# A change to a kernel

A Trainium2 kernel in raw Bass. Each change is traced through the code before it is run; then its result is given, and at the end why.

## The inputs

From the reference program:

~~~python
kernel_name = 'mk_gnn_ffn_d1_gnn_r8_eb9bb8'
~~~

The reference program's inputs, by name, type and shape:

~~~text
x: float32 [6250, 256]
src: int32 [100000]
dst: int32 [100000]
edge_weight: float32 [100000]
L0_gnn_Wq1: float32 [256, 256]
L0_gnn_bq1: float32 [256]
L0_gnn_Wk1: float32 [256, 256]
L0_gnn_bk1: float32 [256]
L0_gnn_Wv1: float32 [256, 256]
L0_gnn_bv1: float32 [256]
L0_gnn_We1: float32 [1, 256]
L0_gnn_Wskip1: float32 [256, 256]
L0_gnn_bskip1: float32 [256]
L0_gnn_Wbeta1: float32 [768, 1]
L0_gnn_Wq2: float32 [256, 256]
L0_gnn_bq2: float32 [256]
L0_gnn_Wk2: float32 [256, 256]
L0_gnn_bk2: float32 [256]
L0_gnn_Wv2: float32 [256, 256]
L0_gnn_bv2: float32 [256]
L0_gnn_We2: float32 [1, 256]
L0_gnn_Wskip2: float32 [256, 256]
L0_gnn_bskip2: float32 [256]
L0_gnn_Wbeta2: float32 [768, 1]
L0_ffn_gate_w: float32 [256, 8]
L0_ffn_gate_b: float32 [8]
L0_ffn_w1: float32 [8, 256, 1024]
L0_ffn_b1: float32 [8, 1024]
L0_ffn_w2: float32 [8, 1024, 256]
L0_ffn_b2: float32 [8, 256]
~~~

## The kernel

This version passes the check below. Parts that the changes do not touch are left out, as marked.

~~~python
from contextlib import ExitStack
import numpy as np
import concourse.bass as bass
from concourse import mybir
F32 = mybir.dt.float32
I32 = mybir.dt.int32
ALU = mybir.AluOpType
ACT = mybir.ActivationFunctionType
AX = mybir.AxisListType.X
ds = bass.ds
P = 128
NODES, EDGES, D, HEADS = 6250, 100000, 256, 8
HD = D // HEADS
LAYERS = 3
J = 4
SE = P * J
SUPER = -(-EDGES // SE)
# ... lines 18 to 27 stand in the diff
QX = 2 * D + HEADS
BIG = 1e30
HUGE = 1e38
SCALE = float(HD) ** -0.5
FAR = 1 << 20
START = 1
EXPERTS, FF = 8, 1024
CAP = max(1, -(-5 * NODES // (4 * EXPERTS)))
# ... lines 36 to 48 stand in the diff
    def wait(self):
        self.eng.wait_ge(self.sem, self.base + self.n)
    def link(self, ins):
        self.inc(ins)
        self.wait()
KB = 13
KACT = 4
SEMAPHORES = ""
def build(nc, a, out):
    dram = lambda name, shape, dt=F32: nc.dram_tensor(name, shape, dt, kind="Internal").ap()
# ... lines 59 to 66 stand in the diff
    y_dram = dram("y_dram", (EXPERTS * 2 * HALF, D))
    with ExitStack() as ctx:
        def sb(name, shape, dt=F32):
            return ctx.enter_context(nc.sbuf_tensor("s_" + name, shape, dt))
# ... lines 71 to 74 left out
        psQ = pb("psQ", [P, 4, 512])
        psG = pb("psG", [P, 512])
# ... lines 77 to 83 stand in the diff
        iota_c = sb("iota_c", [P, 1])
        ident = sb("ident", [P, P])
        tri = sb("tri", [P, P])
        ones = sb("ones", [P, P])
        selA = sb("selA", [PB, HEADS])
# ... lines 89 to 119 stand in the diff
        lhs2 = sb("lhs2", [HEADS, U, HEADS])
        ccol = sb("ccol", [PB, 1])
        gd = sb("gd", [PB, 1])
# ... lines 123 to 134 stand in the diff
        rden = sb("rden", [P, 2, HEADS])
        tew = sb("tew", [P, 2, HEADS])
# ... lines 137 to 139 left out
        stats = sb("stats", [P, 2, 6])
        mv = sb("mv", [P, 2, 2])
# ... lines 142 to 148 stand in the diff
            n = int(np.prod(shape))
            assert at + n <= room, (at, n)
            names = " ".join(f"d{i}" for i in range(len(shape)))
            flat = of[:, at:at + n]
            if dt is not None:
                flat = flat.bitcast(dt)
            if len(shape) == 1:
                return flat, at + n
            return flat.rearrange(f"p ({names}) -> p {names}",
                                  **{f"d{i}": x for i, x in enumerate(shape)}), at + n
# ... lines 159 to 163 left out
        ewF, o = view(o, 2, SE)
        dloc, o = view(o, 2, SE)
        res2, o = view(o, 2, SE + 1)
# ... lines 167 to 187 stand in the diff
        qxb, o = view(o, 2, QX)
        qprod, o = view(o, D)
# ... lines 190 to 202 left out
        kv_in = [[sem(f"kv_in_{r}_{i}") for i in range(U)] for r in range(2)]
        q_in = [sem(f"q_in_{i}") for i in range(U)]
# ... lines 205 to 207 left out
        hb_in = [sem(f"hb_in_{i}") for i in range(2)]
        pst = [sem(f"proj_stored_{i}") for i in range(2)]
# ... lines 210 to 234 stand in the diff
        NGATE = NBLK * EXPERTS
        o = 0
        hm, o = view(o, FF // P, 2 * HALF, of=accT, room=ACCN)
# ... lines 238 to 243 left out
        run, o = view(o, NBLK, EXPERTS, of=accT, room=ACCN)
# ... lines 245 to 248 left out
        base, o = view(o, NBLK, of=accT, room=ACCN)
# ... lines 250 to 263 left out
        xsc, _ = view(o, EU, D)
        yb, _ = view(o1, CT, D)
# ... lines 266 to 537 left out
        def _(sp):
            sp.dma_start(lastI[0:KH, :], a["last"].to_broadcast([KH, SUPER - 1])).then_inc(s["last_in"], 16)
            sp.wait_ge(s["steps_ready"], 1)
            for g in range(2):
                for h in range(HEADS):
                    sp.dma_start(res_dram[g * KH * HEADS + h:(g + 1) * KH * HEADS:HEADS, :],
                                 res2[0:KH, g, :]).then_inc(s["setup_st"], 16)
                for i in range(3):
                    sp.dma_start(meta_dram[i:i + 1, g * KH:(g + 1) * KH].rearrange("a k -> k a"),
# ... lines 547 to 553 stand in the diff
            sp.wait_ge(s["setup_st"], 2 * (HEADS + 3) * 16 + 16)
# ... lines 555 to 563 left out
            with sp.Fori(0, LAYERS) as l:
# ... lines 565 to 568 left out
                sp.dma_start(bias_bc[:, :], a["bcat"][ds(l, 1), :].to_broadcast([P, 4 * D])).then_inc(s["w_in"], 16)
                sp.dma_start(we_bc[:, :], a["we"][ds(l, 1), :].to_broadcast([P, D])).then_inc(s["w_in"], 16)
# ... lines 571 to 573 left out
                with sp.Fori(0, PAIRS) as m:
                    for r in range(2):
                        sp.wait_ge(s["tr_done"], l * NBLK + m * 2 + r + 1)
                        sp.dma_start(hb[:, r, :], h_dram[ds((m * 2 + r) * P, P), :]).then_inc(hb_in[r], 16)
# ... lines 578 to 595 stand in the diff
                with sp.Fori(0, LOOPS) as m:
                    for r in range(EU):
                        sp.wait_ge(s["hout_ready"], l * PAIRS + m * EU + r + 1)
                        sp.dma_start(xr[:, r, :, :], qx_dram[ds((m * EU + r) * 2 * P, 2 * P), 0:D]
                                     .rearrange("(n p) d -> p n d", n=2)).then_inc(xr_in[r], 16)
# ... lines 601 to 611 stand in the diff
            pool.iota(part_i[:, 1:3], [[KH, 2]], base=0, channel_multiplier=1).then_inc(s["iotas"], 1)
            pool.iota(sel_i[0:PB, 0:HEADS], [[-1, HEADS]], base=0, channel_multiplier=1).then_inc(s["iotas"], 1)
            pool.iota(sel_i[0:PB, HEADS:HEADS + U], [[-HEADS, U]], base=0, channel_multiplier=1
                      ).then_inc(s["iotas"], 1)
            pool.iota(sel_i[0:HEADS, HEADS + U:], [[0, U], [1, HEADS]], base=0, channel_multiplier=-1
# ... lines 617 to 629 stand in the diff
                    pool.indirect_dma_start(dst[0:KH, g, :], None, a[name],
                                            bass.IndirectOffsetOnAxis(ap=tI[0:KH, g:g + 1], axis=0)
# ... lines 632 to 637 left out
            with pool.Fori(0, LAYERS) as l:
# ... lines 639 to 643 left out
                pool.memset(accT[:, :], 0.0).then_inc(s["acc_zero"], 1)
                with pool.Fori(0, PAIRS) as m:
                    for r in range(2):
                        pool.wait_ge(s["pout"], l * NBLK + m * 2 + r + 1)
                        pool.dma_start(kv_dram[ds((m * 2 + r) * P, P), :], kvb[:, r, :]).then_inc(pst[r], 16)
                        pool.dma_start(qx_dram[ds((m * 2 + r) * P, P), :], qxb[:, r, :]).then_inc(pst[r], 16)
# ... lines 650 to 670 stand in the diff
                        pool.wait_ge(s["hout_ready"], l * PAIRS + m * EU + r + 1 + EU)
# ... lines 672 to 675 left out
        def _(act):
# ... lines 677 to 681 left out
            act.wait_ge(s["zero_st"], ZERO_DMAS * 16)
            with act.Fori(0, LAYERS) as l:
                with act.Fori(0, PAIRS) as m:
                    for r in range(2):
                        gi = l * NBLK + m * 2 + r
                        act.wait_ge(s["tr_done"], gi + 1 + 2)
# ... lines 688 to 734 stand in the diff
                        act.wait_ge(s["z_ready"], l * PAIRS + m * EU + r + 1)
                        act.activation(ez[:, :], zc[:, :], ACT.Exp, scale=-1.0).then_inc(s["z_exp"], 1)
            moe_act(act)
        @block.tensor
        def _(pe):
            pe.wait_ge(s["steps_ready"], 1)
            for g in range(2):
                for i, arr in enumerate((srcF, dloc, ewF)):
                    bank = (psQ[:, 0, :], psQ[:, 1, :], psQ[:, 2, :], psQ[:, 3, :], psG[:, :], psA[:, :])[3 * g + i]
                    for j in range(J):
                        last = pe.transpose(bank[:, j * P:j * P + KH], arr[0:KH, g, j:SE:J], ident[0:KH, 0:KH])
                    last.then_inc(s["setup_t"], 1)
            pe.wait_ge(s["setup_done"], 1)
            with pe.Fori(0, LAYERS) as l:
                pe.wait_ge(s["w_in"], (l + 1) * (7 * 16))
                held(pe)
                with pe.Fori(0, PAIRS) as m:
                    for r in range(2):
                        gi = l * NBLK + m * 2 + r
                        pe.wait_ge(hb_in[r], (l * PAIRS + m + 1) * 16)
                        pe.wait_ge(s["hT_done"], gi + START)
                        for c in range(2):
                            last = pe.transpose(psG[:, c * P:(c + 1) * P], hb[:, r, c * P:(c + 1) * P], ident[:, :])
                        last.then_inc(s["tr_done"], 1)
                        pe.wait_ge(s["hT_done"], gi + 1 + START)
                        pe.wait_ge(s["ev_done"], gi + 1)
                        for half in range(2):
                            for c in range(2):
                                last = pe.matmul(psQ[:, 2 * r + half, :], hT[:, r, c, :],
# ... lines 764 to 833 stand in the diff
        def _(dve):
            setup = Chain(dve, s["setup_chain"])
# ... lines 836 to 887 left out
            r_first, r_last, r_blk, cont, whole, t0, t1, t2, t3, crs = [x[0:HEADS, :] for x in row]
# ... lines 889 to 896 stand in the diff
            dve.tensor_scalar(dn8[:, :], cont, 1.0, BIG, ALU.subtract, ALU.mult)
            dve.tensor_scalar(dd8[:, :], whole, 1.0, BIG, ALU.subtract, ALU.mult)
# ... lines 899 to 907 left out
            def layer_norm(x, y, it, free, n_free):
                ln.at(it)
                for n in range(2):
                    last = dve.bn_stats(stats[:, n, :], x[:, n, :])
# ... lines 912 to 930 left out
            with dve.Fori(0, LAYERS) as l:
# ... lines 932 to 936 left out
                def project(m, first):
                    for r in range(2):
# ... lines 939 to 944 left out
                        dve.tensor_tensor(qxb[:, r, 0:2 * D], psQ[:, 2 * r + 1, :], bias_bc[:, 2 * D:],
                                          ALU.add).then_inc(s["ev_done"], 1)
                        dve.wait_ge(s["ev_done"], gi + 1 + 2)
                        pc.link(dve.tensor_tensor(qprod, qxb[:, r, D:2 * D], we_bc[:, :], ALU.mult))
                        dve.tensor_reduce(qxb[:, r, 2 * D:QX], qprod.rearrange("p (h d) -> p h d", h=HEADS),
                                          AX, ALU.add).then_inc(s["pout"], 1)
# ... lines 951 to 971 stand in the diff
                    cb.at(bn.g)
                    dve.wait_ge(s["res_in"], (bn.g + 1) * 16)
                    dve.wait_ge(s["at_done"], bn.g + 1)
# ... lines 975 to 988 stand in the diff
                                                   ALU.add, ALU.max))
                    cb.inc(dve.tensor_tensor_scan(M[:, ::-1], res[:, SE:0:-1], F2[:, ::-1], -BIG,
                                                  ALU.add, ALU.max))
                    cb.wait()
                    dve.sem_inc(s["scanned"], 1)
# ... lines 994 to 1048 stand in the diff
                ep = Chain(dve, s["ep_chain"], 12)
                with dve.Fori(0, LOOPS) as m:
                    for r in range(EU):
                        it = l * PAIRS + m * EU + r
# ... lines 1053 to 1059 stand in the diff
                        ep.inc(dve.tensor_tensor(tew[:, :, :], two[:, :, :, HD + 1], rden[:, :, :], ALU.mult))
                        ep.link(dve.tensor_tensor(split(ov), two[:, :, :, 0:HD], bc(rden[:, :, :]), ALU.mult))
# ... lines 1062 to 1067 left out
                        dve.tensor_reduce(zc[:, :], q1, AX, ALU.add).then_inc(s["z_ready"], 1)
# ... lines 1069 to 1114 left out
~~~

## The check

Each version is built for the chip and then run in the instruction-level simulator with its race detector on. The run must end, and the outputs must be finite and agree with the reference within bounds. A version can fail by a data race, a semaphore race, a deadlock, NaN or inf, wrong values, a read of memory that it has not written, or a refusal by the build. The simulator fills memory that was never written with NaN and refuses most reads of bytes that still belong to an earlier tile.

## Change 1, to the kernel above

~~~diff
--- before.py
+++ after.py
@@ -18,10 +18,13 @@
 NBLK = 50
 REAL_BLK = -(-NODES // P)
 NPAD = NBLK * P
-U = 4
+U = 5
 STEPS = -(-(SUPER + REAL_BLK - 1) // U) * U
 NB = STEPS // U
-KH = STEPS // 2
+RS = 2 * U
+LAG = 7
+KH = -(-STEPS // 2)
+SLOTS = 2 * KH
 PB = U * HEADS
 AW = HD + 2
 QW = D + HEADS
@@ -36,13 +39,12 @@
 CAPP = 1024
 CT = CAPP // P
 HALF = 489
-assert NB % 2 == 1 and NBLK % 10 == 0 and 2 * HALF >= CAP and STEPS % 2 == 0
+assert NB % 2 == 1 and NBLK % 10 == 0 and 2 * HALF >= CAP
 class Chain:
     def __init__(self, eng, sem, per=None, start=0):
         self.eng, self.sem, self.per, self.start, self.base, self.n = eng, sem, per, start, start, 0
-    def at(self, iteration):
-        assert self.n in (0, self.per), (self.n, self.per)
-        self.base, self.n = iteration * self.per + self.start, 0
+    def at(self, iteration, done=0):
+        self.base, self.n = iteration * self.per + self.start, done
     def inc(self, ins):
         self.n += 1
         ins.then_inc(self.sem, 1)
@@ -59,8 +61,8 @@
     h_dram = dram("h_dram", (NPAD, D))
     kv_dram = dram("kv_dram", (NPAD, 2 * D))
     qx_dram = dram("qx_dram", (NPAD, QX))
-    res_dram = dram("res_dram", (STEPS * HEADS, SE + 1))
-    meta_dram = dram("meta_dram", (4, STEPS))
+    res_dram = dram("res_dram", (SLOTS * HEADS, SE + 1))
+    meta_dram = dram("meta_dram", (4, SLOTS))
     x2_dram = dram("x2_dram", (NPAD, D))
     xn_dram = dram("xn_dram", (NPAD, D))
     slots_dram = dram("slots_dram", (EXPERTS * CAPP, D))
@@ -77,7 +79,6 @@
         psA = pb("psA", [P, 512])
         psT = pb("psT", [P, 512])
         psB = pb("psB", [P, 512])
-        iota_i = sb("iota_i", [P, SUPER], I32)
         part_i = sb("part_i", [P, 4], I32)
         sel_i = sb("sel_i", [P, HEADS + U + U * HEADS], I32)
         iota_r = sb("iota_r", [P, P])
@@ -89,31 +90,29 @@
         selB = sb("selB", [PB, U])
         selD = sb("selD", [HEADS, U, HEADS])
         e8 = sb("e8", [P, EXPERTS])
-        srcI = sb("srcI", [P, STEPS, J], I32)
-        ndl = sb("ndl", [P, STEPS, J])
-        ewT = sb("ewT", [P, STEPS, J])
-        dn8 = sb("dn8", [HEADS, STEPS])
-        dd8 = sb("dd8", [HEADS, STEPS])
-        blkI = sb("blkI", [1, STEPS], I32)
+        srcI = sb("srcI", [P, SLOTS, J], I32)
+        ndl = sb("ndl", [P, SLOTS, J])
+        ewT = sb("ewT", [P, SLOTS, J])
+        dn8 = sb("dn8", [HEADS, SLOTS])
+        dd8 = sb("dd8", [HEADS, SLOTS])
+        blkI = sb("blkI", [1, SLOTS], I32)
         crossc = sb("crossc", [PB, NB])
         accT = sb("acc", [P, NBLK * HEADS * AW])
         acc = accT[:, :].rearrange("p (b h w) -> p b h w", b=NBLK, h=HEADS)
+        accF = accT[:, :].rearrange("p (b w) -> p b w", b=NBLK)
         RING = 2 * U * J * 2 * D
         ringT = sb("ring", [P, RING])
         kv = ringT[:, :].rearrange("p (r s j w) -> p r s j w", r=2, s=U, j=J)
         G = sb("G", [P, 2, U, J, P])
         OH = sb("OH", [P, 2, J, P])
         qring = sb("qring", [P, U, QW])
-        prod = sb("prod", [P, 2, J, D])
-        al1 = sb("al1", [P, 2, J, HEADS])
-        al2 = sb("al2", [P, 2, J, HEADS])
+        prod = sb("prod", [P, J, HEADS, HD + 1])
         alpha = sb("alpha", [P, 2, J, U, HEADS])
         res = sb("res", [PB, SE + 1])
         F1 = sb("F1", [PB, SE])
         F2 = sb("F2", [PB, SE])
         M = sb("M", [PB, SE])
-        Dm = sb("Dm", [PB, SE])
-        pT = sb("pT", [PB, SE])
+        Dm, pT = F1, F2
         LB = sb("LB", [PB, U])
         Us = sb("Us", [HEADS, U + 1])
         cc = sb("cc", [HEADS, U])
@@ -123,12 +122,11 @@
         gx = sb("gx", [PB, 1])
         gm = sb("gm", [PB, PB])
         crossOH = sb("crossOH", [PB, P])
-        pB = sb("pB", [P, J, U, HEADS])
-        fB = sb("fB", [P, U, HEADS])
+        pB = sb("pB", [P, 2, J, U, HEADS])
+        fB = sb("fB", [P, 2, U, HEADS])
         W = sb("W", [P, 2, J, HEADS, AW])
         idxb = sb("idxb", [P, 2, U, J], I32)
         we_bc = sb("we_bc", [P, D])
-        wb_bc = sb("wb_bc", [P, 3, D])
         wA = sb("wA", [P, D])
         wB = sb("wB", [P, D])
         den = sb("den", [P, 2, HEADS])
@@ -142,7 +140,6 @@
         ve = sb("ve", [P, 2])
         sd = sb("sd", [P, 2])
         rstd = sb("rstd", [P, 2])
-        lastI = sb("lastI", [P, SUPER - 1], I32)
         tI = sb("tI", [P, 2], I32)
         small3 = sb("small3", [P, 2, 3])
         def view(at, *shape, of=ringT, room=RING, dt=None):
@@ -167,21 +164,24 @@
         posA, o = view(o, SUPER - 1)
         cmpT, o = view(o, SUPER - 1)
         kcol, o = view(o, 2)
+        iota_i, o = view(o, SUPER, dt=I32)
+        lastI, o = view(o, SUPER - 1, dt=I32)
         tcol, o = view(o, 2)
         nbc, o = view(o, 2)
         o += o % 2
         row = [None] * 10
         for i in range(10):
-            row[i], _ = view(i * STEPS, STEPS, of=accT, room=NBLK * HEADS * AW)
+            row[i], _ = view(i * SLOTS, SLOTS, of=accT, room=NBLK * HEADS * AW)
         EU = 5
         ACCN = NBLK * HEADS * AW
-        o = 10 * STEPS
+        o = 10 * SLOTS
         lx, o = view(o, EU, 2, D, of=accT, room=ACCN)
         ly, o = view(o, EU, 2, D, of=accT, room=ACCN)
         lh, o = view(o, EU, 2, D, of=accT, room=ACCN)
         o = 0
         wcat, o = view(o, 2, 4 * D)
         bias_bc, o = view(o, 4 * D)
+        wb_bc, o = view(o, 3, D)
         hb, o = view(o, 2, D)
         hT, o = view(o, 2, 2, P)
         kvb, o = view(o, 2, 2 * D)
@@ -210,25 +210,39 @@
         PAIRS = NBLK // 2
         LOOPS = PAIRS // EU
         class Batch:
-            def __init__(self, l, B, par, half):
-                self.B, self.par = B, par
-                self.g = l * NB + B
-                self.use = l * ((NB + 1) // 2 if par == 0 else NB // 2) + half
-            def k(self, i):
-                return self.B * U + i
-            def n(self, i):
-                return self.g * U + i
+            def __init__(self, l, m, c):
+                self.B, self.r = m * 2 + c, c % 2
+                self.g = l * NB + self.B
+                self.use = l * ((NB + 1 - self.r) // 2) + (m + c // 2)
+        class Step:
+            def __init__(self, batch, i):
+                self.batch, self.i, self.r, self.use = batch, i, batch.r, batch.use
+                self.k, self.n = batch.B * U + i, batch.g * U + i
+                self.half = (batch.r * U + i) % 2
         def edge_loop(eng, l, body):
-            body(Batch(l, 0, 0, 0), None)
-            with eng.Fori(0, NB // 2) as m:
-                body(Batch(l, m * 2 + 1, 1, m), Batch(l, m * 2, 0, m))
-                body(Batch(l, m * 2 + 2, 0, m + 1), Batch(l, m * 2 + 1, 1, m))
-            body(None, Batch(l, NB - 1, 0, NB // 2))
+            def run(m, c, inside=False):
+                def batch(d):
+                    return Batch(l, m, c + d) if inside or 0 <= c + d < NB else None
+                def step(d):
+                    b = batch(d // U)
+                    return None if b is None else Step(b, d % U)
+                body(step, batch)
+            loops = (NB - 3) // 2
+            for c in range(-1, 2):
+                run(0, c)
+            with eng.Fori(0, loops) as m:
+                for c in range(2, 4):
+                    run(m, c, True)
+            for c in range(2 + 2 * loops, NB + 2):
+                run(0, c)
         def rounds(eng, n, body):
             body(0, True)
             with eng.Fori(1, n) as m:
                 body(m, False)
-        ZERO_DMAS = EXPERTS * CAPP * D // (P * 2 * U * J * P)
+        ZERO_DMAS = 4
+        ZW = EXPERTS * CAPP * D // (P * ZERO_DMAS)
+        zeros = G[:, :, :, :, :].rearrange('p r i j n -> p (r i j n)')[:, 0:ZW]
+        split = lambda x: x.rearrange("p n (h d) -> p n h d", h=HEADS)
         flat3 = lambda x: x.rearrange("p b e -> p (b e)")
         def held(eng):
             eng.sem_inc(s["held"], 1)
@@ -547,7 +561,7 @@
                                  small3[0:KH, g, i:i + 1], allow_slow_non_contiguous=True).then_inc(s["setup_st"], 16)
             sp.wait_ge(s["setup_st"], 2 * (HEADS + 3) * 16)
             for i in range(3):
-                sp.dma_start(row[i][0:HEADS, :], meta_dram[i:i + 1, :].to_broadcast([HEADS, STEPS])
+                sp.dma_start(row[i][0:HEADS, :], meta_dram[i:i + 1, :].to_broadcast([HEADS, SLOTS])
                              ).then_inc(s["rows_in"], 16)
             sp.wait_ge(s["rows_ready"], 1)
             sp.dma_start(meta_dram[3:4, :], row[9][0:1, :]).then_inc(s["setup_st"], 16)
@@ -578,18 +592,17 @@
                 for r in range(2):
                     sp.wait_ge(pst[r], (l + 1) * (PAIRS * 32))
                 held(sp)
-                def body(an, bn):
+                def body(step, batch):
+                    an = batch(0)
                     if an is None:
                         return
-                    blocks = []
-                    for i in range(U):
-                        blocks.append(sp.value_load(blkI[0:1, ds(an.k(i), 1)], min_val=0,
-                                                    max_val=NBLK - 1))
-                    for i, b in enumerate(blocks):
-                        sp.wait_ge(s["q_ready"], (an.n(i) + 1) * 2)
-                        sp.dma_start(qring[:, i, :], qx_dram[ds(b * P, P), 2 * D - D:QX]).then_inc(q_in[i], 16)
+                    steps = [step(i) for i in range(U)]
+                    blocks = [sp.value_load(blkI[0:1, ds(x.k, 1)], min_val=0, max_val=NBLK - 1) for x in steps]
+                    for x, b in zip(steps, blocks):
+                        sp.wait_ge(s["q_ready"], (x.n + 1) * 2)
+                        sp.dma_start(qring[:, x.i, :], qx_dram[ds(b * P, P), D:QX]).then_inc(q_in[x.i], 16)
                     sp.wait_ge(s["scanned"], an.g + START)
-                    sp.dma_start(res[:, :], res_dram[ds(an.k(0) * HEADS, PB), :]).then_inc(s["res_in"], 16)
+                    sp.dma_start(res[:, :], res_dram[ds(steps[0].k * HEADS, PB), :]).then_inc(s["res_in"], 16)
                 edge_loop(sp, l, body)
                 sp.wait_ge(s["acc_done"], (l + 1) * STEPS + START)
                 held(sp)
@@ -601,11 +614,13 @@
             moe_sync(sp)
         @block.gpsimd
         def _(pool):
-            for name, n in (("q_ready", 2 * U), ("agg_done", 2 * U), ("v_used", 2 * U), ("qb_free", 2), ("tr_done", 2),
+            for name, n in (("q_ready", 2 * U), ("agg_done", RS), ("v_used", RS), ("k_used", 2), ("et_done", 2),
+                            ("w_dve", RS), ("w_act", RS), ("scaled", RS), ("tr_done", 2),
                             ("mm_done", 2), ("ev_done", 2), ("hout_ready", EU), ("ln_done", EU), ("y_mm", 2 * CT),
                             ("y_ev", 2), ("fo_done", EU)):
                 pool.sem_inc(s[name], n)
-            for name in ("scanned", "hT_done", "pb_done", "w_dve", "acc_done", "oh_done", "chain_B", "act_B", "h_cp"):
+            for name in ("scanned", "hT_done", "pb_done", "alpha_ready", "acc_done", "oh_done", "chain_B", "act_B",
+                         "h_cp"):
                 pool.sem_inc(s[name], START)
             pool.iota(iota_i[:, :], [[1, SUPER]], base=0, channel_multiplier=0).then_inc(s["iotas"], 1)
             pool.iota(part_i[:, 0:1], [[1, 1]], base=0, channel_multiplier=1).then_inc(s["iotas"], 1)
@@ -617,13 +632,11 @@
                       ).then_inc(s["iotas"], 1)
             pool.memset(ones[:, :], 1.0).then_inc(s["iotas"], 1)
             pool.memset(Us[:, :], 0.0).then_inc(s["iotas"], 1)
-            pool.memset(G[:, :, :, :, :].rearrange("p r i j n -> p (r i j n)"), 0.0).then_inc(s["zeros"], 1)
+            pool.memset(zeros, 0.0).then_inc(s["zeros"], 1)
             pool.wait_ge(s["zeros"], 1)
-            ZW = 2 * U * J * P
             flat_slots = slots_dram.rearrange("(p r) d -> p (r d)", p=P)
             for i in range(ZERO_DMAS):
-                pool.dma_start(flat_slots[:, i * ZW:(i + 1) * ZW], G[:, :, :, :, :].rearrange(
-                    "p r i j n -> p (r i j n)")).then_inc(s["zero_st"], 16)
+                pool.dma_start(flat_slots[:, i * ZW:(i + 1) * ZW], zeros).then_inc(s["zero_st"], 16)
             pool.wait_ge(s["t_ready"], 1)
             for g in range(2):
                 for name, dst in (("dst", rawI), ("src", srcR), ("ew", ewF)):
@@ -650,21 +663,23 @@
                 for r in range(2):
                     pool.wait_ge(pst[r], (l + 1) * (PAIRS * 32))
                 held(pool)
-                def body(an, bn):
+                def body(step, batch):
+                    an = batch(0)
                     if an is None:
                         return
                     for i in range(U):
-                        pool.wait_ge(s["v_used"], an.n(i) + 1)
-                        held(pool)
-                        pool.tensor_copy(idxb[:, an.par, i, :], srcI[:, ds(an.k(i), 1), :].rearrange(
-                            "p k j -> p (k j)")).then_inc(s["idx_done"], 1)
-                        pool.wait_ge(s["idx_done"], an.n(i) + 1)
+                        x = step(i)
+                        pool.wait_ge(s["v_used"], x.n + 1)
+                        if i == 0:
+                            held(pool)
+                            pool.tensor_copy(idxb[:, an.r, :, :], srcI[:, ds(x.k, U), :]).then_inc(s["idx_done"], 1)
+                            pool.wait_ge(s["idx_done"], an.g + 1)
                         held(pool)
                         for j in range(J):
                             pool.indirect_dma_start(
-                                kv[:, an.par, i, j, :], None, kv_dram,
-                                bass.IndirectOffsetOnAxis(ap=idxb[:, an.par, i, j:j + 1], axis=0)
-                            ).then_inc(kv_in[an.par][i], 16)
+                                kv[:, an.r, i, j, :], None, kv_dram,
+                                bass.IndirectOffsetOnAxis(ap=idxb[:, an.r, i, j:j + 1], axis=0)
+                            ).then_inc(kv_in[an.r][i], 16)
                 edge_loop(pool, l, body)
                 with pool.Fori(0, LOOPS) as m:
                     for r in range(EU):
@@ -688,47 +703,67 @@
                         act.wait_ge(s["mm_done"], gi + 1)
                         act.activation(hT[:, r, :, :].rearrange("p c t -> p (c t)"), psG[:, 0:D], ACT.Copy
                                        ).then_inc(s["hT_done"], 1)
-                def build_G(an, i):
-                    act.wait_ge(s["agg_done"], an.n(i) + 1)
+                def build_G(x):
+                    act.wait_ge(s["agg_done"], x.n + 1)
                     for j in range(J):
-                        act.activation(G[:, an.par, i, j, :], iota_r[:, :], ACT.Abs,
-                                       bias=ndl[:, ds(an.k(i), 1), j]).then_inc(s["g_abs"], 1)
-                    act.wait_ge(s["g_abs"], (an.n(i) + 1) * J)
-                    flat = G[:, an.par, i, :, :].rearrange("p j n -> p (j n)")
+                        act.activation(G[:, x.r, x.i, j, :], iota_r[:, :], ACT.Abs,
+                                       bias=ndl[:, ds(x.k, 1), j]).then_inc(s["g_abs"], 1)
+                    act.wait_ge(s["g_abs"], (x.n + 1) * J)
+                    flat = G[:, x.r, x.i, :, :].rearrange("p j n -> p (j n)")
                     act.activation(flat, flat, ACT.Relu, bias=1.0, scale=-1.0).then_inc(s["g_ready"], 1)
-                def copy_OH(an, i):
-                    act.wait_ge(s["gt_done"], an.n(i) + 1)
-                    act.wait_ge(s["q_ready"], an.n(i) * 2 - 2 + 2 * U)
-                    act.activation(OH[:, i % 2, :, :].rearrange("p j e -> p (j e)"), psG[:, :], ACT.Copy
+                def copy_OH(x):
+                    act.wait_ge(s["gt_done"], x.n + 1)
+                    act.wait_ge(s["q_ready"], x.n * 2 - 2 + 2 * U)
+                    act.activation(OH[:, x.half, :, :].rearrange("p j e -> p (j e)"), psG[:, :], ACT.Copy
                                    ).then_inc(s["oh_done"], 1)
-                def body(an, bn):
-                    if an is not None:
-                        build_G(an, 0)
-                        build_G(an, 1)
-                        for i in range(U - 1):
-                            copy_OH(an, i)
-                            if i + 2 < U:
-                                build_G(an, i + 2)
-                    if bn is not None:
-                        act.wait_ge(s["chain_B"], bn.g * KB + 10 + START)
-                        act.wait_ge(s["pb_done"], bn.g + START)
-                        act.activation(pT[:, :], Dm[:, :], ACT.Exp, scale=SCALE).then_inc(s["act_B"], 1)
-                        act.wait_ge(s["chain_B"], bn.g * KB + 11 + START)
-                        act.activation(gx[:, :], gd[:, :], ACT.Exp, scale=SCALE).then_inc(s["act_B"], 1)
-                    if an is not None:
-                        copy_OH(an, U - 1)
-                    if bn is not None:
-                        act.wait_ge(s["pb_done"], bn.g + 1 + START)
-                        act.wait_ge(s["w_dve"], bn.g * U + START)
-                        act.wait_ge(s["acc_done"], bn.g * U + START)
-                        act.activation(pB[:, :, :, :].rearrange("p j s h -> p (j s h)"),
-                                       psB[:, 128:128 + J * PB], ACT.Copy).then_inc(s["act_B"], 1)
-                        act.activation(fB[:, :, :].rearrange("p s h -> p (s h)"), psB[:, 64:64 + PB], ACT.Copy,
-                                       bias=1.0).then_inc(s["act_B"], 1)
-                        act.wait_ge(s["act_B"], bn.g * KACT + KACT + START)
-                        for i in range(U):
-                            act.wait_ge(s["agg_done"], bn.n(i) - 1 + 2 * U)
-                            act.activation(W[:, i % 2, :, :, HD], pB[:, :, i, :], ACT.Copy).then_inc(s["w_act"], 1)
+                def edge_term(x):
+                    act.wait_ge(s["alpha_ready"], x.n + START)
+                    for jj in range(2):
+                        act.wait_ge(s["k_used"], x.n * 2 + jj + 1 + 2)
+                        for j in (2 * jj, 2 * jj + 1):
+                            last = act.activation(prod[:, j, :, HD], psQ[:, j, D:QW], ACT.Copy,
+                                                  scale=ewT[:, ds(x.k, 1), j])
+                        last.then_inc(s["et_done"], 1)
+                def exponentials(bn):
+                    act.wait_ge(s["chain_B"], bn.g * KB + 10 + START)
+                    act.wait_ge(s["pb_done"], bn.g + START)
+                    act.activation(pT[:, :], Dm[:, :], ACT.Exp, scale=SCALE).then_inc(s["act_B"], 1)
+                    act.wait_ge(s["chain_B"], bn.g * KB + 11 + START)
+                    act.activation(gx[:, :], gd[:, :], ACT.Exp, scale=SCALE).then_inc(s["act_B"], 1)
+                def copy_weights(bn):
+                    act.wait_ge(s["pb_done"], bn.g + 1 + START)
+                    for name in ("w_dve", "w_act", "scaled"):
+                        act.wait_ge(s[name], bn.g * U - U + RS)
+                    act.activation(pB[:, bn.r, :, :, :].rearrange("p j s h -> p (j s h)"),
+                                   psB[:, 128:128 + J * PB], ACT.Copy).then_inc(s["act_B"], 1)
+                    act.activation(fB[:, bn.r, :, :].rearrange("p s h -> p (s h)"), psB[:, 64:64 + PB], ACT.Copy,
+                                   bias=1.0).then_inc(s["act_B"], 1)
+                def weight_column(x):
+                    act.wait_ge(s["act_B"], x.batch.g * KACT + 3 + START)
+                    act.wait_ge(s["agg_done"], x.n - 1 + RS)
+                    act.activation(W[:, x.half, :, :, HD], pB[:, x.r, :, x.i, :], ACT.Copy).then_inc(s["w_act"], 1)
+                def keep_sums(x):
+                    b = act.value_load(blkI[0:1, ds(x.k, 1)], min_val=0, max_val=NBLK - 1)
+                    here = accF[:, ds(b, 1), :].rearrange("p b w -> p (b w)")
+                    act.wait_ge(s["agg_done"], x.n + 1 + RS)
+                    held(act)
+                    act.activation(here, psA[:, 0:HEADS * AW], ACT.Copy).then_inc(s["acc_done"], 1)
+                def body(step, batch):
+                    for i in range(U):
+                        if step(i):
+                            edge_term(step(i))
+                        if i == 1 and batch(-1):
+                            exponentials(batch(-1))
+                        if i == 2 and batch(-1):
+                            copy_weights(batch(-1))
+                        if step(i - LAG - 1):
+                            keep_sums(step(i - LAG - 1))
+                        if step(i - LAG):
+                            weight_column(step(i - LAG))
+                        if step(i + 2):
+                            build_G(step(i + 2))
+                        if step(i + 2):
+                            copy_OH(step(i + 2))
                 edge_loop(act, l, body)
                 with act.Fori(0, LOOPS) as m:
                     for r in range(EU):
@@ -764,70 +799,79 @@
                                                  wcat[:, c, half * 2 * D:(half + 1) * 2 * D],
                                                  start=(c == 0), stop=(c == 1))
                         last.then_inc(s["mm_done"], 1)
-                def turn_G(an, i):
-                    pe.wait_ge(s["g_ready"], an.n(i) + 1)
-                    pe.wait_ge(s["oh_done"], an.n(i) + START)
+                def turn_G(x):
+                    pe.wait_ge(s["g_ready"], x.n + 1)
+                    pe.wait_ge(s["oh_done"], x.n + START)
                     for j in range(J):
-                        last = pe.transpose(psG[:, j * P:(j + 1) * P], G[:, an.par, i, j, :], ident[:, :])
+                        last = pe.transpose(psG[:, j * P:(j + 1) * P], G[:, x.r, x.i, j, :], ident[:, :])
                     last.then_inc(s["gt_done"], 1)
-                def expand_q(an, i):
-                    pe.wait_ge(s["oh_done"], an.n(i) + 1 + START)
-                    pe.wait_ge(q_in[i], (an.g + 1) * 16)
+                def expand_q(x):
+                    pe.wait_ge(s["oh_done"], x.n + 1 + START)
+                    pe.wait_ge(q_in[x.i], (x.batch.g + 1) * 16)
                     for jj in range(2):
-                        pe.wait_ge(s["qb_free"], an.n(i) * 2 + jj + 1)
+                        pe.wait_ge(s["et_done"], x.n * 2 + jj + 1)
                         for j in (2 * jj, 2 * jj + 1):
-                            last = pe.matmul(psQ[:, j, 0:QW], OH[:, i % 2, j, :], qring[:, i, :],
+                            last = pe.matmul(psQ[:, j, 0:QW], OH[:, x.half, j, :], qring[:, x.i, :],
                                              start=True, stop=True)
                         last.then_inc(s["q_ready"], 1)
-                def body(an, bn):
-                    if an is not None:
-                        turn_G(an, 0)
-                        turn_G(an, 1)
-                        expand_q(an, 0)
-                    if bn is not None:
-                        pe.wait_ge(s["alpha_ready"], (bn.g + 1) * U)
-                        pe.wait_ge(s["chain_B"], bn.g * KB + START)
-                        for j in range(J):
-                            last = pe.transpose(psT[0:PB, j:SE:J], alpha[:, bn.par, j, :, :].rearrange(
-                                "p s h -> p (s h)"), ident[:, :])
-                        last.then_inc(s["at_done"], 1)
-                    if an is not None:
-                        turn_G(an, 2)
-                        expand_q(an, 1)
-                    if bn is not None:
-                        pe.wait_ge(s["act_B"], bn.g * KACT + START)
-                        pe.wait_ge(s["chain_B"], bn.g * KB + 2 + START)
-                        held(pe)
-                        pe.matmul(psB[0:HEADS, 0:U], selA[:, :], LB[:, :], start=True, stop=True
-                                  ).then_inc(s["max_up"], 1)
-                        pe.wait_ge(s["chain_B"], bn.g * KB + 5 + START)
-                        held(pe)
-                        pe.matmul(psB[0:PB, 32:33], lhs2[:, :, :].rearrange("a s h -> a (s h)"), ones[0:HEADS, 0:1],
-                                  start=True, stop=True).then_inc(s["max_down"], 1)
-                    if an is not None:
-                        for i in range(2, U):
-                            if i + 1 < U:
-                                turn_G(an, i + 1)
-                            expand_q(an, i)
-                    if bn is not None:
-                        pe.wait_ge(s["chain_B"], bn.g * KB + KB + START)
-                        held(pe)
-                        pe.matmul(psB[:, 64:64 + PB], crossOH[:, :], gm[:, :], start=True, stop=True)
-                        pe.wait_ge(s["act_B"], bn.g * KACT + 1 + START)
-                        held(pe)
-                        for j in range(J):
-                            last = pe.transpose(psB[:, 128 + j * PB:128 + (j + 1) * PB], pT[:, j:SE:J],
-                                                ident[0:PB, 0:PB])
-                        last.then_inc(s["pb_done"], 1)
-                        for i in range(U):
-                            pe.wait_ge(s["w_dve"], bn.n(i) + 1 + START)
-                            pe.wait_ge(s["w_act"], bn.n(i) + 1)
-                            pe.wait_ge(s["acc_done"], bn.n(i) + START)
-                            for j in range(J):
-                                last = pe.matmul(psA[:, 0:HEADS * AW], G[:, bn.par, i, j, :],
-                                                 W[:, i % 2, j, :, :].rearrange("p h w -> p (h w)"),
-                                                 start=(j == 0), stop=(j == J - 1))
-                            last.then_inc(s["agg_done"], 1)
+                def turn_scores(bn):
+                    pe.wait_ge(s["alpha_ready"], (bn.g + 1) * U + START)
+                    pe.wait_ge(s["chain_B"], bn.g * KB + START)
+                    held(pe)
+                    for j in range(J):
+                        last = pe.transpose(psT[0:PB, j:SE:J], alpha[:, bn.r, j, :, :].rearrange(
+                            "p s h -> p (s h)"), ident[:, :])
+                    last.then_inc(s["at_done"], 1)
+                def maxima_up(bn):
+                    pe.wait_ge(s["act_B"], bn.g * KACT + START)
+                    pe.wait_ge(s["chain_B"], bn.g * KB + 2 + START)
+                    held(pe)
+                    pe.matmul(psB[0:HEADS, 0:U], selA[:, :], LB[:, :], start=True, stop=True
+                              ).then_inc(s["max_up"], 1)
+                def maxima_down(bn):
+                    pe.wait_ge(s["chain_B"], bn.g * KB + 5 + START)
+                    held(pe)
+                    pe.matmul(psB[0:PB, 32:33], lhs2[:, :, :].rearrange("a s h -> a (s h)"), ones[0:HEADS, 0:1],
+                              start=True, stop=True).then_inc(s["max_down"], 1)
+                def turn_weights(bn):
+                    pe.wait_ge(s["chain_B"], bn.g * KB + KB + START)
+                    held(pe)
+                    pe.matmul(psB[:, 64:64 + PB], crossOH[:, :], gm[:, :], start=True, stop=True)
+                    pe.wait_ge(s["act_B"], bn.g * KACT + 1 + START)
+                    held(pe)
+                    for j in range(J):
+                        last = pe.transpose(psB[:, 128 + j * PB:128 + (j + 1) * PB], pT[:, j:SE:J],
+                                            ident[0:PB, 0:PB])
+                    last.then_inc(s["pb_done"], 1)
+                def add_up(x):
+                    b = pe.value_load(blkI[0:1, ds(x.k, 1)], min_val=0, max_val=NBLK - 1)
+                    here = accF[:, ds(b, 1), :].rearrange("p b w -> p (b w)")
+                    pe.wait_ge(s["w_dve"], x.n + 1 + RS)
+                    pe.wait_ge(s["w_act"], x.n + 1 + RS)
+                    pe.wait_ge(s["acc_done"], x.n + START)
+                    for j in range(J):
+                        pe.matmul(psA[:, 0:HEADS * AW], G[:, x.r, x.i, j, :],
+                                  W[:, x.half, j, :, :].rearrange("p h w -> p (h w)"), start=(j == 0), stop=False)
+                    pe.wait_ge(s["scaled"], x.n + 1 + RS)
+                    held(pe)
+                    pe.matmul(psA[:, 0:HEADS * AW], ident[:, :], here, start=False, stop=True
+                              ).then_inc(s["agg_done"], 1)
+                def body(step, batch):
+                    for i in range(U):
+                        if step(i + 1):
+                            expand_q(step(i + 1))
+                        if step(i + 2):
+                            turn_G(step(i + 2))
+                        if i == U - 1 and batch(0):
+                            turn_scores(batch(0))
+                        if i == 0 and batch(-1):
+                            maxima_down(batch(-1))
+                        if i == 1 and batch(-1):
+                            turn_weights(batch(-1))
+                        if step(i - LAG):
+                            add_up(step(i - LAG))
+                        if i == U - 1 and batch(0):
+                            maxima_up(batch(0))
                 edge_loop(pe, l, body)
             moe_pe(pe)
         @block.vector
@@ -889,8 +933,8 @@
             dve.wait_ge(s["rows_in"], 3 * 16)
             dve.tensor_copy(blkI[:, :], r_blk[0:1, :])
             dve.memset(cont[:, 0:1], 0.0)
-            setup.link(dve.tensor_tensor(cont[:, 1:], r_blk[:, 1:], r_blk[:, :STEPS - 1], ALU.is_equal))
-            setup.link(dve.tensor_tensor(t0[:, 1:], r_first[:, 1:], r_last[:, :STEPS - 1], ALU.is_equal))
+            setup.link(dve.tensor_tensor(cont[:, 1:], r_blk[:, 1:], r_blk[:, :SLOTS - 1], ALU.is_equal))
+            setup.link(dve.tensor_tensor(t0[:, 1:], r_first[:, 1:], r_last[:, :SLOTS - 1], ALU.is_equal))
             setup.link(dve.tensor_tensor(cont[:, 1:], cont[:, 1:], t0[:, 1:], ALU.mult))
             setup.link(dve.tensor_tensor(whole, r_first, r_last, ALU.is_equal))
             setup.link(dve.tensor_tensor(whole, whole, cont, ALU.mult))
@@ -951,21 +995,19 @@
                 rounds(dve, PAIRS, project)
                 dve.wait_ge(s["acc_zero"], l + 1)
                 dve.wait_ge(s["cross_in"], U * 16)
-                def scores(an, i):
+                def scores(x):
+                    dve.wait_ge(s["alpha_ready"], x.n + START)
                     for jj in range(2):
-                        dve.wait_ge(s["q_ready"], an.n(i) * 2 + jj + 1 + 2 * U)
+                        dve.wait_ge(s["q_ready"], x.n * 2 + jj + 1 + 2 * U)
                         if jj == 0:
-                            dve.wait_ge(kv_in[an.par][i], (an.use + 1) * (16 * J))
+                            dve.wait_ge(kv_in[x.r][x.i], (x.use + 1) * (16 * J))
                         jr = slice(2 * jj, 2 * jj + 2)
-                        dve.tensor_tensor(prod[:, i % 2, jr, :], psQ[:, jr, 0:D], kv[:, an.par, i, jr, 0:D], ALU.mult)
-                        dve.tensor_tensor(al2[:, i % 2, jr, :], psQ[:, jr, D:QW],
-                                          ewT[:, ds(an.k(i), 1), jr].rearrange("p k j -> p (k j)").unsqueeze(2)
-                                          .to_broadcast([P, 2, HEADS]), ALU.mult).then_inc(s["qb_free"], 1)
-                    dve.wait_ge(s["qb_free"], (an.n(i) + 1) * 2 + 2)
-                    dve.tensor_reduce(al1[:, i % 2, :, :], prod[:, i % 2, :, :].rearrange("p j (h d) -> p j h d", h=HEADS),
-                                      AX, ALU.add).then_inc(s["chain_A"], 1)
-                    dve.wait_ge(s["chain_A"], an.n(i) + 1)
-                    dve.tensor_tensor(alpha[:, an.par, :, i, :], al1[:, i % 2, :, :], al2[:, i % 2, :, :], ALU.add
+                        dve.tensor_tensor(prod[:, jr, :, 0:HD], split(psQ[:, jr, 0:D]),
+                                          split(kv[:, x.r, x.i, jr, 0:D]), ALU.mult).then_inc(s["k_used"], 1)
+                def reduce_scores(x):
+                    dve.wait_ge(s["k_used"], (x.n + 1) * 2 + 2)
+                    dve.wait_ge(s["et_done"], (x.n + 1) * 2 + 2)
+                    dve.tensor_reduce(alpha[:, x.r, :, x.i, :], prod[:, :, :, :], AX, ALU.add
                                       ).then_inc(s["alpha_ready"], 1)
                 cb = Chain(dve, s["chain_B"], KB, START)
                 def maxima_1(bn):
@@ -975,14 +1017,16 @@
                     cb.link(dve.tensor_tensor_scan(F1[:, :], res[:, 0:SE], psT[0:PB, :], -BIG, ALU.add, ALU.max))
                     cb.inc(dve.tensor_scalar(LB[:, :], selB[:, :], F1[:, SE - 1:SE], None, ALU.mult))
                 def maxima_2(bn):
+                    cb.at(bn.g, 2)
                     dve.wait_ge(s["max_up"], bn.g + 1)
-                    cb.link(dve.tensor_tensor_scan(Us[:, 1:], dd8[:, ds(bn.k(0), U)], psB[0:HEADS, 0:U], Us[:, 0:1],
+                    cb.link(dve.tensor_tensor_scan(Us[:, 1:], dd8[:, ds(bn.B * U, U)], psB[0:HEADS, 0:U], Us[:, 0:1],
                                                    ALU.add, ALU.max))
-                    cb.link(dve.tensor_tensor(cc[:, :], Us[:, 0:U], dn8[:, ds(bn.k(0), U)], ALU.add))
+                    cb.link(dve.tensor_tensor(cc[:, :], Us[:, 0:U], dn8[:, ds(bn.B * U, U)], ALU.add))
                     cb.inc(dve.tensor_tensor(lhs2[:, :, :], selD[:, :, :],
                                              cc[:, :].unsqueeze(2).to_broadcast([HEADS, U, HEADS]), ALU.mult))
                     cb.inc(dve.tensor_copy(Us[:, 0:1], Us[:, U:U + 1]))
                 def maxima_3(bn):
+                    cb.at(bn.g, 6)
                     dve.wait_ge(s["max_down"], bn.g + 1)
                     cb.link(dve.tensor_copy(ccol[:, :], psB[0:PB, 32:33]))
                     cb.link(dve.tensor_tensor_scan(F2[:, :], res[:, 0:SE], psT[0:PB, :], ccol[:, 0:1],
@@ -994,55 +1038,46 @@
                     cb.inc(dve.tensor_tensor(Dm[:, :], psT[0:PB, :], M[:, :], ALU.subtract))
                     cb.inc(dve.tensor_tensor(gd[:, :], ccol[:, :], M[:, 0:1], ALU.subtract))
                 def maxima_4(bn):
+                    cb.at(bn.g, 11)
                     cb.inc(dve.tensor_scalar(crossOH[:, :], iota_r[0:PB, :], crossc[:, ds(bn.B, 1)], None,
                                              ALU.is_equal))
                     dve.wait_ge(s["act_B"], bn.g * KACT + 2 + START)
                     cb.inc(dve.scalar_tensor_tensor(gm[:, :], ident[0:PB, 0:PB], gx[:, 0:1], ident[0:PB, 0:PB],
                                                     ALU.mult, ALU.subtract))
-                def weigh(bn, i):
-                    dve.wait_ge(s["act_B"], bn.g * KACT + 3 + START)
-                    dve.wait_ge(s["agg_done"], bn.n(i) - 1 + 2 * U)
-                    dve.tensor_tensor(W[:, i % 2, :, :, 0:HD],
-                                      kv[:, bn.par, i, :, D:2 * D].rearrange("p j (h d) -> p j h d", h=HEADS),
-                                      pB[:, :, i, :].unsqueeze(3).to_broadcast([P, J, HEADS, HD]), ALU.mult
+                def weigh(x):
+                    dve.wait_ge(s["act_B"], x.batch.g * KACT + 3 + START)
+                    dve.wait_ge(s["agg_done"], x.n - 1 + RS)
+                    dve.tensor_tensor(W[:, x.half, :, :, 0:HD], split(kv[:, x.r, x.i, :, D:2 * D]),
+                                      pB[:, x.r, :, x.i, :].unsqueeze(3).to_broadcast([P, J, HEADS, HD]), ALU.mult
                                       ).then_inc(s["v_used"], 1)
-                    dve.tensor_tensor(W[:, i % 2, :, :, HD + 1], pB[:, :, i, :],
-                                      ewT[:, ds(bn.k(i), 1), :].rearrange("p k j -> p (k j)").unsqueeze(2)
+                    dve.tensor_tensor(W[:, x.half, :, :, HD + 1], pB[:, x.r, :, x.i, :],
+                                      ewT[:, ds(x.k, 1), :].rearrange("p k j -> p (k j)").unsqueeze(2)
                                       .to_broadcast([P, J, HEADS]), ALU.mult).then_inc(s["w_dve"], 1)
-                def add_up(bn, i):
-                    b = dve.value_load(blkI[0:1, ds(bn.k(i), 1)], min_val=0, max_val=NBLK - 1)
+                def rescale(x):
+                    b = dve.value_load(blkI[0:1, ds(x.k, 1)], min_val=0, max_val=NBLK - 1)
                     here = acc[:, ds(b, 1), :, :].rearrange("p b h w -> p (b h) w")
-                    dve.wait_ge(s["act_B"], bn.g * KACT + 4 + START)
-                    dve.wait_ge(s["acc_done"], bn.n(i) + START)
-                    dve.tensor_tensor(here, here, fB[:, i, :].unsqueeze(2).to_broadcast([P, HEADS, AW]), ALU.mult
-                                      ).then_inc(s["scaled"], 1)
-                    dve.wait_ge(s["scaled"], bn.n(i) + 1)
-                    dve.wait_ge(s["agg_done"], bn.n(i) + 1 + 2 * U)
-                    dve.tensor_tensor(here, here, psA[:, 0:HEADS * AW].rearrange("p (h w) -> p h w", h=HEADS),
-                                      ALU.add).then_inc(s["acc_done"], 1)
-                def body(an, bn):
-                    if an is not None:
-                        scores(an, 0)
-                    if bn is not None:
-                        maxima_1(bn)
-                    if an is not None:
-                        scores(an, 1)
-                    if bn is not None:
-                        maxima_2(bn)
-                    if an is not None:
-                        for i in range(2, U - 1):
-                            scores(an, i)
-                    if bn is not None:
-                        maxima_3(bn)
-                    if an is not None:
-                        scores(an, U - 1)
-                    if bn is not None:
-                        maxima_4(bn)
-                        weigh(bn, 0)
-                        for i in range(U):
-                            if i + 1 < U:
-                                weigh(bn, i + 1)
-                            add_up(bn, i)
+                    dve.wait_ge(s["act_B"], x.batch.g * KACT + 4 + START)
+                    dve.wait_ge(s["acc_done"], x.n + START)
+                    dve.tensor_tensor(here, here, fB[:, x.r, x.i, :].unsqueeze(2).to_broadcast([P, HEADS, AW]),
+                                      ALU.mult).then_inc(s["scaled"], 1)
+                def body(step, batch):
+                    for i in range(U):
+                        if step(i):
+                            scores(step(i))
+                        if i == 0 and batch(-1):
+                            maxima_2(batch(-1))
+                        if step(i - LAG):
+                            weigh(step(i - LAG))
+                        if step(i):
+                            reduce_scores(step(i))
+                        if i == 1 and batch(-1):
+                            maxima_4(batch(-1))
+                        if step(i - LAG):
+                            rescale(step(i - LAG))
+                        if i == 0 and batch(-1):
+                            maxima_3(batch(-1))
+                        if i == U - 1 and batch(0):
+                            maxima_1(batch(0))
                 edge_loop(dve, l, body)
                 dve.wait_ge(s["acc_done"], (l + 1) * STEPS + START)
                 held(dve)
@@ -1053,7 +1088,6 @@
                         ep.at(it)
                         two = acc[:, ds((m * EU + r) * 2, 2), :, :]
                         bc = lambda x: x.unsqueeze(3).to_broadcast([P, 2, HEADS, HD])
-                        split = lambda x: x.rearrange("p n (h d) -> p n h d", h=HEADS)
                         over = lambda w: w[:, :].unsqueeze(1).to_broadcast([P, 2, D])
                         ep.link(dve.tensor_scalar(den[:, :, :], two[:, :, :, HD], 1e-16, None, ALU.add))
                         ep.link(dve.reciprocal(rden[:, :, :], den[:, :, :]))
~~~

### Trace

1. The diff in order.
- U 4→5. STEPS = ceil(244/5)·5 = 245, NB = 49, KH = 123, SLOTS = 246, RS = 10, LAG = 7, PB = 40.
- `Chain.at` takes `done`. `res_dram`, `meta_dram` and the row tables use SLOTS.
- `Dm, pT = F1, F2`; `al1` and `al2` go; `prod` is single with 33 columns per head; `pB` and `fB` get two halves; `wb_bc`, `iota_i` and `lastI` move into the ring.
- `Batch`, `Step` and `edge_loop` become a skewed pipeline. ZERO_DMAS = 4, `zeros` a slice of G.
- sp and pool: one index copy per batch. Start counts change.
- act: `edge_term`, `weight_column`, `keep_sums`. pe: `add_up` also adds `here` by identity. dve: `reduce_scores`, `rescale`, split maxima.

2. Trip counts. `loops` = 23.
- The prologue runs c = -1, 0, 1, the loop m = 0..22 with c = 2, 3, the tail c = 48, 49, 50.
- First loop trip: the oldest offset is -8, `d // U` = -2, batch 0. Last trip: c = 3, d = 6 gives batch 44+4 = 48.
- At c = 50, i = 2, `step(-6)` is batch 48 step 4, so the last `keep_sums` runs; i = 3 gives batch 49, None.
- Batches 0..48 each run once. `use` is l·25+B//2 for r=0 and l·24+B//2 for r=1, matching 25 and 24 uses per layer.

3. Space is tight, so bytes per partition, rounded to 32.
- accT 54400, ring 81920, G 20480, OH 4096, qring 5280, prod 4224, W 8704: 179104.
- srcI/ndl/ewT 11808, dn8/dd8/blkI 2976, crossc 224, alpha 1280, res 2080, F1/F2/M 6144, pB 1280, fB 320: 26112, total 205216.
- we/wA/wB 3072, iota_r/ident/tri/ones 2048, crossOH 512, gm, lhs2, selD and idxb 640: 6272, total 211488.
- The small tiles, sel_i and stats among them, add about 1180, near 212670. The Trainium skill gives about 208 KiB usable. It fits narrowly; some declaration lines are left out, three of them between small statistics tiles. A residual risk.

4. Views. Rows end at 2460, `lx..lh` at 10140 of 13600. `zeros` is 4096 columns of G's 5120, and 4·4096·128 = 2097152 covers `slots_dram`. The setup uses `j * P + KH` with 123 ≤ 128. psB ends at 128+160 = 288 of 512 columns.

5. Does the extra step 244 break an index? Block k−t is at most 244−195 = 49, inside NBLK−1; slot 245 is never loaded by the loops. Nodes end in block 48, so G is zero in block 49. How crossc is loaded is left out, so no fault can be taken from there.

6. Does the single idxb copy overwrite indices that DMAs still read? At i = 0 pool waits only for `v_used` ≥ n+1, step n−10 weighed, while steps n−9..n−6 read the other rows. On dve, `weigh(i - LAG)` follows `scores(i)`, which waited for the full `kv_in`. `v_used` of n−10 thus implies gathers through n−3 have landed. The count itself orders it; the same wait frees the kv slot.

7. prod, single. `scores` and `edge_term` both wait for `alpha_ready` ≥ n+START, reduce n−1 finished. The reduce waits for `k_used` ≥ 2(n+1)+2 and `et_done` ≥ 2(n+1)+2, both started at 2. Columns 0..31 come from dve, 32 from act, so all 33 are written.

8. psQ banks. dve reads banks 2jj, 2jj+1 after `q_ready`; act reads them after `k_used` 2n+jj+3, so only once dve is through with that pair. pe refills after `et_done` ≥ 2n+jj+1, which is step n−1's half jj. No two engines share a bank.

9. F1 and F2 aliases. Chain counts are F1 1, LB 2, then 3..6, ccol 7, F2 8, M 9, Dm 10, gd 11, then 12, 13 = KB.
- Dm overwrites F1 after LB was waited for at count 3.
- act writes pT over F2 after count 10, past M's read of F2.
- The next F1 write at slot 4 follows `maxima_4`, which waited for act_B +2.
- The next F2 write, slot 0 of c = b+2, follows `weigh` of batch b at slot 2 of c = b+1. That waited for act_B +3, hence `pb_done`, so pe has read pT. crossOH and gm close the same way.

10. psB and psT. `maxima_up` waits for act_B g·4+START, all earlier copies; `turn_weights` waits for chain 13 and act_B +1. `turn_scores` waits for chain g·13+START, past the Dm read. Closed by count.

11. pB and fB halves. `copy_weights` waits for `w_dve`, `w_act`, `scaled` ≥ 5g−5+10, steps through batch g−2, within a layer the last users of that half.

12. Accumulation. For step n pe waits for `acc_done` n+1, runs four matmuls with the first `start=True`, waits for `scaled` n+11, then adds ident·here. act copies psA back after `agg_done` n+11 and increments `acc_done`; `rescale(n+1)` waits for that. One group is open in psA, and the sum equals the old scaled value plus the products. Operands are fp32 in SBUF, 272 columns ≤ 512.

13. W and G. `weigh` and `weight_column` need `agg_done` n−1+10, step n−2. G reuse waits for n+1, step n−10. At the layer edge both n=244 and 245 use half 0, but dve passed `acc_done` (l+1)·245+1 and act passed the last `agg_done` first.

14. Deadlock, middle batch.
- Slot 0: dve scores(0) → act edge_term(0), build_G(2) → pe expand_q(1), turn_G(2). dve's maxima_2 → pe maxima_down → dve maxima_3. rescale(−7) needs keep_sums(−8), whose sum pe issued a slot before.
- Slot 1: act exponentials need dve's slot 0 chain 10 and 11; pe's turn_G(3) follows them; maxima_4 needs only act, and turn_weights only maxima_4.
- Slot 2: act's copy_weights needs slot 1's `pb_done`, then weigh(−5) proceeds.
- Slot 4: reduce(4) → turn_scores → maxima_1 → maxima_up; rescale(−3) needs keep_sums(−4), added in slot 3.
- Pool's gather n needs weigh(n−10), at dve slot n−3. sp's res load needs `scanned` from slot 0 and is used at slot 4. No cycle.

15. wb_bc in the ring lies at 3072..3840, beside bias_bc. Its load and read are left out; wA and wB stay outside the ring and serve the epilogue. Nothing printed shows a late read.

16. Weighing. No printed line yields an unordered pair, a cycle or a changed value. The leftovers are the narrow space margin, the unseen crossc and wb_bc lines, and more `value_load`s. The riskiest new access is the whole-batch idxb overwrite, closed by `kv_in` in `scores` ahead of `weigh`. The forecast is a pass.

Verdict before the run: it passes the check (chance of passing: 78 in 100).

### Result

The version passed the check.

## Why change 1 passed

A near version produced NaN or inf:

~~~text
NonfiniteError: slots_dram has 4096 nan elements, 1.5625%
~~~

From that version to this one:

~~~diff
--- before.py
+++ after.py
@@ -240,5 +240,7 @@
             with eng.Fori(1, n) as m:
                 body(m, False)
-        ZERO_DMAS = EXPERTS * CAPP * D // (P * 2 * U * J * P)
+        ZERO_DMAS = 4
+        ZW = EXPERTS * CAPP * D // (P * ZERO_DMAS)
+        zeros = G[:, :, :, :, :].rearrange('p r i j n -> p (r i j n)')[:, 0:ZW]
         split = lambda x: x.rearrange("p n (h d) -> p n h d", h=HEADS)
         flat3 = lambda x: x.rearrange("p b e -> p (b e)")
@@ -631,11 +633,9 @@
             pool.memset(ones[:, :], 1.0).then_inc(s["iotas"], 1)
             pool.memset(Us[:, :], 0.0).then_inc(s["iotas"], 1)
-            pool.memset(G[:, :, :, :, :].rearrange("p r i j n -> p (r i j n)"), 0.0).then_inc(s["zeros"], 1)
+            pool.memset(zeros, 0.0).then_inc(s["zeros"], 1)
             pool.wait_ge(s["zeros"], 1)
-            ZW = 2 * U * J * P
             flat_slots = slots_dram.rearrange("(p r) d -> p (r d)", p=P)
             for i in range(ZERO_DMAS):
-                pool.dma_start(flat_slots[:, i * ZW:(i + 1) * ZW], G[:, :, :, :, :].rearrange(
-                    "p r i j n -> p (r i j n)")).then_inc(s["zero_st"], 16)
+                pool.dma_start(flat_slots[:, i * ZW:(i + 1) * ZW], zeros).then_inc(s["zero_st"], 16)
             pool.wait_ge(s["t_ready"], 1)
             for g in range(2):
~~~

The place most easily broken is the zero fill of `slots_dram`, because its DMA size was tied to G and G grows with U. It holds 8·1024·256 = 2097152 elements, 16384 columns on each of 128 partitions. At U = 4 the old `ZW = 2 * U * J * P` was 4096 and four DMAs covered them exactly. At U = 5 it is 5120, and the floor division in `ZERO_DMAS` gives 3: 15360 columns, so 1024 stay unwritten.

The lines `ZERO_DMAS = 4` and `ZW = EXPERTS * CAPP * D // (P * ZERO_DMAS)` restore 4·4096 = 16384, and `zeros` takes 4096 of G's 5120 columns.

The near version's message fits. Each partition carries 64 rows, and the last 4 rows of every 64 were not zeroed. 4096 elements at 1.5625% means an access of 262144, likely one expert's 1024 rows. The 16 NaN rows would be four such tails, the other twelve likely overwritten by routed tokens. The deciding rule is the code's arithmetic plus the stated NaN fill of unwritten memory.

The deeper pipeline is held by its counts, for example gathers landed before `weigh` increments `v_used`.

On a chip. No chip run of this version is shown, and a pass in the simulator leaves that open.

The trace in hindsight. The forecast was right. Step 4 decided it: 4·4096·128 = 2097152 covers `slots_dram`, and `zeros` fits in G. It did not compute that the old formula would give 3 DMAs. Steps 6 to 13 close the reuse of idxb, prod, psQ, F1/F2, pB/fB, psA and W with correct counts. The result settles for the simulator the open doubts of steps 3, 5 and 15: the narrow space margin with unprinted declarations, the left-out `crossc` load, and the left-out load and read of `wb_bc`. Those three steps rested partly on left-out lines.

To carry over. When an unroll factor sizes a buffer that is also the source of a fixed fill, recompute the DMA count times width against the destination. A floor division that was exact before can leave a tail unwritten.
